# A change to a kernel

A Trainium2 kernel in raw Bass. Each change is traced through the code before it is run; then its result is given, and at the end why.

## The inputs

From the reference program:

~~~python
kernel_name = 'mk_metaformer_d2_conv_nhwc256_r4_5b2418'
~~~

The reference program's inputs, by name, type and shape:

~~~text
x: float32 [8, 56, 56, 64]
L0_conv_W: float32 [64, 64]
L0_ffn_gate_w: float32 [64, 16]
L0_ffn_gate_b: float32 [16]
L0_ffn_w1: float32 [16, 64, 128]
L0_ffn_w2: float32 [16, 64, 128]
L0_ffn_w3: float32 [16, 128, 64]
L1_conv_offset_w: float32 [3, 3, 64, 27]
L1_conv_offset_b: float32 [1, 1, 1, 27]
L1_conv_dcn_weight: float32 [64, 64, 3, 3]
L1_ffn_attention_mask: float32 [8, 1, 1, 1024]
L1_ffn_wr: float32 [64, 1]
L1_ffn_br: float32 [1]
L1_ffn_w1: float32 [64, 256]
L1_ffn_b1: float32 [256]
L1_ffn_w2: float32 [256, 64]
L1_ffn_b2: float32 [64]
~~~

## The kernel

This version passes the check below. Parts that the changes do not touch are left out, as marked.

~~~python
from contextlib import ExitStack
import numpy as np
import concourse.bass as bass
from concourse import mybir
ACT_STEPS = (1, 4, 7)
SAMPLE_STEPS = (0, 2, 3, 5, 6)
EVAC_STEPS = (1, 2, 4, 5)
ADD_STEP = 7
WEIGH_STEPS = (1, 3, 7)
def metaformer_kernel(nc, x, conv_w, gate_w, gate_b, w1, w2, w3, off_w, off_b, dcn_w, wr, br, f1, fb1, f2, fb2,
                      ident_in, grid_in, rank_in, pick_in, tri_in, bits_in, out):
    f32, f16, i32, u32 = mybir.dt.float32, mybir.dt.float16, mybir.dt.int32, mybir.dt.uint32
    ALU, ACT, AX = mybir.AluOpType, mybir.ActivationFunctionType, mybir.AxisListType
    B, H, W, C = x.shape
    N = H * W
    TP = 2 * W
    T = N // TP
    E, HID = w1.shape[0], w1.shape[2]
    FH = f1.shape[1]
    TAPS = 9
    CT = 4
    CW = CT * TP
    NCH = T // CT
    IW = 392
    JB = 4
    SPB = 2 * JB
    BPH = T // JB
    SPH = SPB * BPH
    SPI = 2 * SPH
    OC = 32
    SIDE = W + 2
    XS = 256.0
    KTOP = int(0.5 * N) - 1
    LNC_EPS, LNT_EPS = 1e-6, 1e-5
    MOE1, MOE2, GATE, OFF, FFN1, ROUTE = range(6)
    NW = 6
    ACT_N = len(ACT_STEPS)
    DVE_STEPS = tuple(u for u in range(SPB) if u not in ACT_STEPS)
    DVE_N = len(DVE_STEPS)
    table = nc.dram_tensor("corner_table", [SIDE * SIDE, 4 * C], f32).ap()
    x3_dram = nc.dram_tensor("x3_scratch", [B, N, C], f32).ap()
    yw_dram = nc.dram_tensor("yw_scratch", [B, N, C], f32).ap()
    ctx = ExitStack()
    with ctx:
        def sb(name, shape, dt=f32):
            return ctx.enter_context(nc.sbuf_tensor(name, shape, dt))
# ... lines 47 to 51 left out
        pick = sb("pick", [128, E * C], f16)
        zero16 = sb("zero16", [128, IW], f16)
        grid = sb("grid", [TP, T, 2 * TAPS])
        rank = sb("rank", [TP, E])
# ... lines 56 to 98 left out
        sq = work[0:TP, 4 * IW:8 * IW].rearrange("p (q b n) -> p q b n", q=2, b=2)
        silu = work[:, 0:2 * CW].rearrange("p (q n) -> p q n", q=2)
        hid = work[:, 2 * CW:6 * CW].rearrange("p (q n) -> p q n", q=4)
        xj = sb("xj", [TP, 2, JB, C])
# ... lines 103 to 112 left out
        index = sb("index", [TP, T * TAPS], u32)
        pool_cell = sb("pool_cell", [TP, 5])
        index_now = sb("index_now", [TP, 2, TAPS], u32)
        G = sb("G", [128, 2, 4 * TAPS * C])
# ... lines 117 to 132 left out
        PS = [ctx.enter_context(nc.psum_tensor(f"PS{i}", [128, 2, 512], f32)) for i in range(4)]
        S = [PS[0][:, 0, :], PS[0][:, 1, :], PS[1][:, 0, :], PS[1][:, 1, :]]
        Y0, Y1, D0, D1 = PS[2][:, 0, :], PS[2][:, 1, :], PS[3][:, 0, :], PS[3][:, 1, :]
        s = {n: ctx.enter_context(nc.semaphore(n)) for n in """
# ... lines 137 to 147 left out
        V, A, P, GP = nc.vector, nc.scalar, nc.tensor, nc.gpsimd
        block = ctx.enter_context(nc.Block())
        def bc(ap, axis, n):
            v = ap.unsqueeze(axis)
            shape = list(v.shape)
            shape[axis] = n
            return v.to_broadcast(shape)
        def tm_dram(t, k):
            return t[bass.ds(k, 1), :, :].rearrange("a (t p) c -> p (a t) c", p=TP)
        @block.sync
        def _(sp):
            x_flat = x.rearrange("b h w c -> b (h w) c")
            def load_x(k):
                sp.dma_start(xin[:, :, :], tm_dram(x_flat, k)).then_inc(s["x_loaded"], 16)
            def write_table(k):
                sp.wait_ge(s["geo_ln"], k + 1)
                for slot, (dy, dx) in enumerate(((1, 1), (1, 0), (0, 1), (0, 0))):
                    tv = table.rearrange("(y x) (s c) -> x y s c", x=SIDE, c=C)
                    for r in range(2):
                        dst = tv[dx:dx + W, dy + r:dy + r + H, slot, :].rearrange("x (t two) c -> x t two c", two=2)[:, :, 0, :]
                        sp.dma_start(dst, xln[r * W:(r + 1) * W, :, :]).then_inc(s["table_written"], 16)
            def back_stores(b):
                sp.wait_ge(s["skip_added"], b + 1)
                sp.dma_start(tm_dram(x3_dram, b), xB[:, :, :]).then_inc(s["x3_stored"], 16)
                sp.wait_ge(s["yw_done"], (b + 1) * NCH)
                sp.dma_start(tm_dram(yw_dram, b), yw[:, :, :]).then_inc(s["yw_stored"], 16)
            load_x(0)
            loads = [(ident[:, :], ident_in), (ident2[0:C, :], ident_in[0:C, 0:C]), (ident2[C:128, :], ident_in[0:C, 0:C]),
# ... lines 176 to 182 left out
                     (fb2r[:, :], fb2.to_broadcast([TP, C]))]
            with nc.allow_non_contiguous_dma(reason="small constants"):
                for dst, src in loads:
                    sp.dma_start(dst, src).then_inc(s["w_loaded"], 16)
# ... lines 187 to 190 left out
            sp.wait_ge(s["w_taken"], 1)
            with nc.allow_non_contiguous_dma(reason="small weights"):
                for h in range(2):
                    r = slice(h * C, (h + 1) * C)
# ... lines 195 to 208 left out
            def image(k, has_back, has_next):
                if has_next:
                    sp.wait_ge(s["x1_added"], 4 * (k + 1))
                    load_x(k + 1)
                if has_back:
                    back_stores(k - 1)
                write_table(k)
            image(0, False, True)
            with sp.Fori(1, B - 1) as k:
                image(k, True, True)
            image(B - 1, True, False)
            back_stores(B - 1)
            sp.wait_ge(s["x3_stored"], 16 * B)
# ... lines 222 to 229 left out
        def _(pool):
            for n in range(2):
                pool.wait_ge(s["amax_done"], n + 1)
                a, b = ((0, 2), (2, NW))[n]
                GP.partition_all_reduce(amax_all[:, a:b], amax[:, a:b], 128, bass.bass_isa.ReduceOp.max).then_inc(s["amax_red"], 1)
            def step(cell):
                GP.tensor_tensor(pool_cell[:, cell:cell + 1], pool_cell[:, 0:1], pool_cell[:, 0:1], ALU.add).then_inc(s["pool_step"], 1)
            def gather_tile(b, u, q, first=False):
                n = (b * T + u * 2 + q) * 3
                if not first:
                    pool.wait_ge(s["val_tr"], (b * T + u * 2 + (q - 1)) * 3)
                step(1 + q)
                GP.tensor_copy(index_now[:, q, :], index[:, bass.ds((u * 2 + q) * TAPS, TAPS)]).then_inc(s["pool_step"], 1)
                pool.wait_ge(s["pool_step"], n + 2)
                step(3 + q)
                for tap in range(TAPS):
                    GP.indirect_dma_start(G[0:TP, q, tap * 4 * C:(tap + 1) * 4 * C], None, table,
                                          bass.IndirectOffsetOnAxis(ap=index_now[:, q, tap:tap + 1], axis=0)).then_inc(gath[q], 16)
            GP.memset(pool_cell[:, :], 0.0).then_inc(s["cell_done"], 1)
            pool.wait_ge(s["cell_done"], 1)
            with pool.Fori(0, B) as b:
                pool.wait_ge(s["geo_done"], b + 1)
                pool.wait_ge(s["table_written"], (b + 1) * 128)
                for q in range(2):
                    gather_tile(b, 0, q, first=True)
                with pool.Fori(1, T // 2) as u:
                    for q in range(2):
                        gather_tile(b, u, q)
        @block.vector
        def _(dve):
            def step(ins):
                dve.drain()
                return ins
            red = lambda o, i, op=ALU.add: V.tensor_reduce(o, i, AX.X, op)
            def split_weights(h, l, src, col):
                V.tensor_scalar(h, src, wscale[:, col:col + 1], None, ALU.mult)
                dve.drain()
                V.scalar_tensor_tensor(l, src, wscale[:, col:col + 1], h, ALU.mult, ALU.subtract)
            def scales(a, b):
                V.tensor_scalar(amax_all[:, a:b], amax_all[:, a:b], 1e-30, None, ALU.max)
                dve.drain()
                V.tensor_scalar(descale[:, a:b].bitcast(i32), amax_all[:, a:b].bitcast(i32), 0x7F800000, None, ALU.bitwise_and)
                dve.drain()
                V.tensor_scalar(wscale[:, a:b].bitcast(i32), descale[:, a:b].bitcast(i32), -1.0, float(262 << 23), ALU.mult, ALU.add)
                dve.drain()
                V.tensor_scalar(descale[:, a:b], descale[:, a:b], 1.0 / (256.0 * XS), None, ALU.mult)
                dve.drain()
            def magnitudes(tensors):
                for col, src in tensors:
                    red(amax[:, col:col + 1], src, ALU.max)
                    red(amin[:, col:col + 1], src, ALU.min)
                dve.drain()
                for col, _src in tensors:
                    V.scalar_tensor_tensor(amax[:, col:col + 1], amin[:, col:col + 1], -1.0, amax[:, col:col + 1], ALU.mult, ALU.max)
# ... lines 284 to 317 left out
            V.memset(cnt16[:, :], 0.0).then_inc(s["const_done"], 1)
            def weigh(b, t, q, u, third):
                if third == 0:
                    dve.wait_ge(gath[q], b * (TAPS * 16 * T // 2) + (u + 1) * (TAPS * 16))
                n = 4 * TAPS // 3
                g = G[0:TP, q, :].rearrange("p (n c) -> p n c", c=C)[:, third * n:(third + 1) * n, :]
                w = corner_w[:, :, :].rearrange("p n s -> p (n s)")[:, bass.ds(t * (4 * TAPS) + third * n, n)]
                ins = V.tensor_tensor(g, g, bc(w, 2, C), ALU.mult)
                if third == 2:
                    ins.then_inc(s["weighted"], 1)
            def sample_add(b, t):
                dve.wait_ge(s["dcn_done"], b * T + t + 1)
                xt = xB[:, :, :].rearrange("p t c -> p (t c)")[:, bass.ds(t * C, C)]
                V.tensor_tensor(xt, xt, D0[0:TP, 448:448 + C], ALU.add)
            def layer_norm(src, eps, rounds):
                red(st[:, 0, :], src)
                dve.drain()
                V.tensor_scalar(st[:, 1, :], st[:, 0, :], 1.0 / C, None, ALU.mult)
                dve.drain()
                V.tensor_tensor(xln[:, :, :], src, bc(st[:, 1, :], 2, C), ALU.subtract)
# ... lines 338 to 347 left out
            def split_l(n, twice):
                dve.wait_ge(s["h_cast"], n + 1)
                if twice:
                    V.tensor_tensor(split[:, :, 2 * C:4 * C].rearrange("p t (a c) -> p t a c", a=2), bc(tmp[:, :, :], 2, 2),
                                    split[:, :, 0:2 * C].rearrange("p t (a c) -> p t a c", a=2), ALU.subtract).then_inc(s["split_done"], 1)
                else:
                    V.tensor_tensor(split[:, :, 2 * C:3 * C], tmp[:, :, :], split[:, :, C:2 * C], ALU.subtract).then_inc(s["split_done"], 1)
            def mixer_norm(k, r, n):
# ... lines 356 to 360 left out
                dve.drain()
                V.tensor_scalar(st[:, 3, :], st[:, 6, :], 1e-12, None, ALU.max).then_inc(s["var_done"], 1)
                dve.wait_ge(s["std_done"], r + 2)
                V.reciprocal(st[:, 5, :], st[:, 4, :])
                dve.drain()
                V.tensor_scalar(st[:, 5, :], st[:, 5, :], XS, None, ALU.mult)
                dve.drain()
                V.tensor_tensor(tmp[:, :, :], xln[:, :, :], bc(st[:, 5, :], 2, C), ALU.mult).then_inc(s["scaled"], 1)
                split_l(n, True)
            def norm_and_split(src, eps, r, n):
                layer_norm(src, eps, r)
                dve.drain()
                V.tensor_scalar(tmp[:, :, :], xln[:, :, :], XS, None, ALU.mult).then_inc(s["scaled"], 1)
                split_l(n, False)
            def mixer_body(g, half_no, tile, nxt):
                for u in range(SPB):
                    if u in DVE_STEPS:
                        dve.wait_ge(s["relu_done"], g + u + 1)
                        dve.wait_ge(s["mixed"], 2 * half_no + g + u + 1)
                        V.tensor_tensor(sq[:, u % 2], relu[:, u % 2], relu[:, u % 2], ALU.mult).then_inc(s["sq_dve"], 1)
                    if tile and u == ADD_STEP:
                        sample_add(*tile)
                    if nxt and u in WEIGH_STEPS:
                        weigh(*nxt, WEIGH_STEPS.index(u))
            def mixer(k, back):
                if back:
                    for third in range(3):
                        weigh(k - 1, 0, 0, 0, third)
                for half in range(2):
                    g0 = k * SPI + half * SPH
                    t0 = half * BPH
                    def body(j, n):
                        q = (t0 + n + 1) % 2
                        u = (j + (t0 + 1 - q)) // 2 if isinstance(j, int) else None
                        return q, u
                    with dve.Fori(0, BPH // 2) as bb:
                        for v in range(2):
                            j = bb * 2 + v
                            nt = t0 + v + 1
                            nxt = (k - 1, bb * 2 + nt, nt % 2, bb + nt // 2) if back else None
                            mixer_body(g0 + j * SPB, k * 2 + half, (k - 1, j + t0) if back else None, nxt)
                    j = BPH - 1
                    nt = t0 + j + 1
                    mixer_body(g0 + j * SPB, k * 2 + half, (k - 1, t0 + j) if back else None,
                               (k - 1, nt, nt % 2, nt // 2) if back else None)
                    for m in range(2):
                        dve.wait_ge(s["y_done"], k * 4 + half * 2 + m + 1)
                        r = slice(half * 14 + m * 7, half * 14 + m * 7 + 7)
                        V.tensor_tensor(x1[:, r, :], xin[:, r, :], S[m][0:TP, 0:7 * C].rearrange("p (t c) -> p t c", c=C),
                                        ALU.add).then_inc(s["x1_added"], 1)
            def gate(k):
# ... lines 412 to 416 left out
                def tt(o, a, b, op):
                    V.tensor_tensor(o, a, b, op)
                    dve.drain()
                def rd(o, a, op):
                    red(o, a, op)
                    dve.drain()
                def first_max(oh, top, src):
                    rd(top, src, ALU.max)
                    tt(oh, src, bc(top, 2, E), ALU.is_equal)
                    tt(c, oh, bc(rank[:, :], 1, T), ALU.mult)
                    rd(den, c, ALU.max)
                    tt(oh, c, bc(den, 2, E), ALU.is_equal)
                dve.wait_ge(s["logits_done"], k + 1)
                V.tensor_scalar(p, D0[0:TP, 0:T * E].rearrange("p (t e) -> p t e", e=E), descale[0:TP, GATE:GATE + 1], None, ALU.mult)
                dve.drain()
                tt(p, p, bc(gbias[:, :], 1, T), ALU.add)
# ... lines 433 to 451 left out
                dve.drain()
                V.tensor_scalar(disp[:, :, :], disp[:, :, :], XS, None, ALU.mult)
                dve.drain()
                V.tensor_copy(dsplit[:, :, 0:E], disp[:, :, :])
                dve.drain()
                V.tensor_tensor(dsplit[:, :, E:2 * E], disp[:, :, :], dsplit[:, :, 0:E], ALU.subtract).then_inc(s["disp_split"], 1)
            def experts_chunk(k, c, tiles, nexts):
                n0 = k * (NCH * E) + c * E
                p0 = k * (NCH * E // 2) + c * (E // 2)
                def scale_pair(p):
                    dve.wait_ge(s["share_ready"], p0 + p + 1)
                    dve.wait_ge(s["down_done"], p0 + p + 1)
                    V.tensor_tensor(scaled_y[:, p % 2, :], Y0[:, 0:CW], share[:, p % 2, :], ALU.mult).then_inc(s["scaled_done"], 1)
                for e in range(E):
                    dve.wait_ge(s["silu_done"], n0 + e + 1)
                    V.scalar_tensor_tensor(hid[:, e % 4, :], S[2 + e % 2][:, 0:CW], descale[:, MOE2:MOE2 + 1], silu[:, e % 2, :],
                                           ALU.mult, ALU.mult).then_inc(s["hid_done"], 1)
                    if e % 2 and e > 1:
                        scale_pair(e // 2 - 1)
                    if tiles and e % 8 == ADD_STEP:
                        sample_add(*tiles[e // 8])
                    if nexts and nexts[e // 8] and e % 8 in WEIGH_STEPS:
                        weigh(*nexts[e // 8], WEIGH_STEPS.index(e % 8))
                scale_pair(E // 2 - 1)
                dve.wait_ge(s["ytm_done"], k * NCH + c + 1)
                xt = x1[:, :, :].rearrange("p t c -> p (t c)")[:, bass.ds(c * (CT * C), CT * C)].rearrange("p (t c) -> p t c", t=CT)
                y = D1[0:TP, :].rearrange("p (t h c) -> p t h c", t=CT, h=2)
                V.tensor_tensor(xt, xt, y[:, :, 0, :], ALU.add)
                dve.drain()
                V.tensor_tensor(xt, xt, y[:, :, 1, :], ALU.add).then_inc(s["x2_added"], 1)
            def geometry(k, has_back):
                base = grid[:, :, :]
                v18 = lambda i: small[:, i, :].rearrange("p (t n) -> p t n", t=T)
                for g in range(2):
                    dve.wait_ge(s["om_tr"], k * 2 + g + 1)
                    nt = 4 if g == 0 else NCH - 4
                    V.tensor_scalar(om[:, 16 * g:16 * g + CT * nt, :].rearrange("p (g s) o -> p g s o", s=CT),
                                    S[2 + g][0:TP, :].rearrange("p (s g o) -> p g s o", s=CT, o=OC)[:, 0:nt],
                                    descale[0:TP, OFF:OFF + 1], None, ALU.mult)
                dve.drain()
                V.tensor_tensor(om[:, :, 0:27], om[:, :, 0:27], bc(obias[:, :], 1, T), ALU.add).then_inc(s["mask_in"], 1)
# ... lines 493 to 510 left out
                dve.drain()
                V.tensor_copy(index[:, :], small[:, 4, 0:T * TAPS])
                dve.drain()
                dve.wait_ge(s["mask_out"], k + 1)
# ... lines 515 to 528 left out
            def ffn(b, r, n):
                dve.drain()
                norm_and_split(xB[:, :, :], LNT_EPS, r, n)
                V.tensor_tensor(xB[:, :, :], xB[:, :, :], xln[:, :, :], ALU.add).then_inc(s["skip_added"], 1)
                dve.wait_ge(s["route_done"], b + 1)
                w = w_all[:, :, :].rearrange("p b t -> p (b t)")[:, bass.ds(b * T, T)]
                V.tensor_scalar(w, D0[0:TP, 0:T], descale[0:TP, ROUTE:ROUTE + 1], brc[:, 0:1], ALU.mult, ALU.add).then_inc(s["route_taken"], 1)
                dve.wait_ge(s["route_taken"], b + 1)
                for c in range(NCH):
                    dve.wait_ge(s["fdown_done"], b * NCH + c + 1)
                    o = yw[:, c * CT:(c + 1) * CT, :]
                    V.tensor_tensor(o, (Y0, Y1)[c % 2][0:TP, 0:CT * C].rearrange("p (t c) -> p t c", c=C), bc(fb2r[:, :], 1, CT), ALU.add)
                    dve.drain()
                    wc = w_all[:, :, :].rearrange("p b t -> p (b t)")[:, bass.ds(b * T + c * CT, CT)]
                    V.tensor_tensor(o, o, bc(wc, 2, C), ALU.mult).then_inc(s["yw_done"], 1)
            def image(k, back):
# ... lines 545 to 550 left out
                gate(k)
                def chunk(c, last):
                    tiles = [(k - 1, c * 2 + 14 + i) for i in range(2)] if back else None
                    nexts = [(k - 1, c * 2 + 15, 1, c + 7), None if last else (k - 1, c * 2 + 16, 0, c + 8)] if back else None
                    experts_chunk(k, c, tiles, nexts)
                with dve.Fori(0, NCH - 1) as c:
                    chunk(c, False)
                chunk(NCH - 1, True)
# ... lines 559 to 564 left out
                dve.drain()
                V.tensor_scalar(tmp[:, :, :], xln[:, :, :], XS, None, ALU.mult).then_inc(s["scaled"], 1)
                V.memset(cnt16[:, :], 0.0).then_inc(s["geo_ln"], 1)
                split_l(n0 + 2 + (1 if back else 0), False)
# ... lines 569 to 581 left out
            def count(n, src):
                with nc.allow_low_precision("counts up to T are exact in float16"):
                    red(cnt16[:, :], src)
                dve.drain()
                V.memset(kf[:, 6, :], 0.0).then_inc(s["count_in"], 1)
                dve.wait_ge(s["count_done"], n + 1)
# ... lines 588 to 592 left out
            count(0, hit)
            V.tensor_scalar(got, D0[0:TP, 0:B], float(KTOP), None, ALU.is_ge)
            dve.drain()
            V.tensor_scalar(sgn, got, 2.0, -1.0, ALU.mult, ALU.add)
            V.tensor_scalar(kth, got, float(KTOP - (N - KTOP + 1)), float(N - KTOP + 1), ALU.mult, ALU.add)
            dve.drain()
            V.tensor_tensor(key, w_all[:, :, :], bc(sgn, 2, T), ALU.mult)
            with dve.Fori(0, 31) as i:
                bit = bits[:, bass.ds(i, 1)].to_broadcast([TP, B])
                dve.drain()
# ... lines 603 to 652 left out
        def _(act):
            def sqrt_round(r):
                act.wait_ge(s["var_done"], r + 1)
                A.activation(st[:, 4, :], st[:, 3, :], ACT.Sqrt).then_inc(s["std_done"], 1)
            def cast_h(n, twice):
                act.wait_ge(s["scaled"], n + 1)
                if twice:
                    A.activation(split[:, :, 0:2 * C].rearrange("p t (a c) -> p t a c", a=2), bc(tmp[:, :, :], 2, 2),
                                 ACT.Copy).then_inc(s["h_cast"], 1)
                else:
                    A.activation(split[:, :, C:2 * C], tmp[:, :, :], ACT.Copy).then_inc(s["h_cast"], 1)
            def sample_evac(b, t, stage):
                if stage < 3:
                    act.wait_ge(s["val_tr"], (b * T + t) * 3 + stage + 1)
                    A.activation(val_cm[:, stage * 3 * TP:(stage + 1) * 3 * TP], D0[:, 0:3 * TP], ACT.Copy).then_inc(s["val_ready"], 1)
                else:
                    act.wait_ge(s["conv_done"], b * T + t + 1)
                    A.activation(dcn_cm[:, :], D0[:, 0:TP], ACT.Copy).then_inc(s["conv_ready"], 1)
            def stage_sources(par, j0):
                A.activation(xj[:, par, :, :].rearrange("p j c -> p (j c)"),
                             xln[:, :, :].rearrange("p t c -> p (t c)")[:, bass.ds(j0 * C, JB * C)], ACT.Copy).then_inc(s["xj_ready"], 1)
            def relu_step(s_no, u):
                act.wait_ge(s["sim_done"], s_no + 1)
                A.activation(relu[:, u % 2], PS[u % 2][0:TP, :, 0:IW], ACT.Relu).then_inc(s["relu_done"], 1)
            def mixer_body(g, body_no, half_no, tile, first, last):
                for u in range(SPB):
                    if u + 1 < SPB or not last:
                        v = (u - 1) % SPB
                        no = body_no + (0 if u else -1)
                        if not (first and u == 0):
                            if v in DVE_STEPS:
                                act.wait_ge(s["sq_dve"], no * DVE_N + DVE_STEPS.index(v) + 1)
                            else:
                                act.wait_ge(s["sq_act"], no * ACT_N + ACT_STEPS.index(v) + 1)
                        relu_step(g + u + 1, u + 1)
                    if u in ACT_STEPS:
                        act.wait_ge(s["relu_done"], g + u + 1)
                        act.wait_ge(s["mixed"], 2 * half_no + g + u + 1)
                        A.activation(sq[:, u % 2], relu[:, u % 2], ACT.Square).then_inc(s["sq_act"], 1)
                    if tile and u in EVAC_STEPS:
                        sample_evac(*tile, EVAC_STEPS.index(u))
            def mixer(k, back):
                for half in range(2):
                    g0 = k * SPI + half * SPH
                    hn = k * 2 + half
                    stage_sources(0, 0)
                    relu_step(g0, 0)
                    def body(j, v, first, last):
                        if not last:
                            act.wait_ge(s["mixed"], 2 * (hn + 1) + g0 + j * SPB)
                            stage_sources(1 - v, (j + 1) * JB)
                        mixer_body(g0 + j * SPB, hn * BPH + j, hn, (k - 1, j + half * BPH) if back else None, first, last)
                    for j in range(2):
                        body(j, j, j == 0, False)
                    with act.Fori(1, BPH // 2) as bb:
                        for v in range(2):
                            body(bb * 2 + v, v, False, False)
                    body(BPH - 1, (BPH - 1) % 2, False, True)
                    act.wait_ge(s["mixed"], 2 * (hn + 1) + g0 + SPH)
                    for blk in range(4):
                        r = (blk % 2) * C
                        ins = A.activation(z_cm[:, blk * IW:(blk + 1) * IW], (Y0, Y1)[blk // 2][r:r + C, 0:IW], ACT.Copy,
                                           scale=1.0 / XS ** 4)
                    ins.then_inc(s["z_ready"], 1)
            def experts_chunk(k, c, tiles):
                n0 = k * (NCH * E) + c * E
                p0 = k * (NCH * E // 2) + c * (E // 2)
                for e in range(E):
                    act.wait_ge(s["up_done"], n0 + e + 1)
                    A.activation(silu[:, e % 2, :], S[e % 2][:, 0:CW], ACT.Silu, scale=descale[:, MOE1:MOE1 + 1]).then_inc(s["silu_done"], 1)
                    if e % 2 == 0:
                        act.wait_ge(s["share_done"], p0 + e // 2 + 1)
                        A.activation(share[:, e // 2 % 2, :], Y1[:, 0:CW], ACT.Copy, scale=1.0 / XS).then_inc(s["share_ready"], 1)
                    if tiles and e % 8 in EVAC_STEPS:
                        sample_evac(*tiles[e // 8], EVAC_STEPS.index(e % 8))
            def ffn(b):
                for c in range(NCH):
                    for m in range(2):
                        act.wait_ge(s["fup_done"], b * (2 * NCH) + 2 * c + m + 1)
                        A.activation(hid[:, (2 * c + m) % 4, :], S[(2 * c + m) % 4][:, 0:CW], ACT.Gelu_apprx_tanh,
                                     bias=fb1c[:, m:m + 1], scale=descale[:, FFN1:FFN1 + 1]).then_inc(s["gelu_done"], 1)
            def evac_tr(n, dsts):
                for i, dst in enumerate(dsts):
                    act.wait_ge(s["tr_done"], n + i + 1)
                    A.activation(dst, S[i % 4][:, 0:CW] if len(dst.shape) == 2 else
                                 S[i % 4][:, 0:CW].rearrange("p (y x) -> p y x", x=W), ACT.Copy).then_inc(s["tr_cm"], 1)
            def image(k, back):
# ... lines 740 to 743 left out
                sqrt_round(r0 + 1)
                cast_h(n0, True)
                with act.Fori(0, NCH) as c:
                    for i, dst in enumerate((xn_hl, xn_hh, xn_ll)):
                        act.wait_ge(s["tr_done"], tr0 + c * 3 + i + 1)
# ... lines 749 to 755 left out
                for c in range(NCH):
                    act.wait_ge(s["disp_tr"], k * NCH + c + 1)
                    A.activation(dT[0:2 * E, c * CW:(c + 1) * CW], S[c % 4][0:2 * E, 0:CW], ACT.Copy).then_inc(s["disp_cm"], 1)
                with act.Fori(0, NCH) as c:
                    experts_chunk(k, c, [(k - 1, c * 2 + 14 + q) for q in range(2)] if back else None)
                if back:
                    sqrt_round(r0 + 3)
# ... lines 763 to 777 left out
            image(0, False)
            with act.Fori(1, B) as k:
                image(k, True)
            with act.Fori(0, T) as t:
                for n in range(4):
                    sample_evac(B - 1, t, n)
            sqrt_round(5 * B - 1)
            cast_h(4 * B - 1, False)
# ... lines 786 to 794 left out
        def _(pe):
            START = "start"
            def mm(o, a, b, start=True, stop=True):
                return P.matmul(o, a, b, start=start, stop=stop, skip_group_check=True)
            def transpose_tile(o, t, kind):
                c0 = {"hl": C, "hh": 0, "ll": 2 * C}[kind]
                return mm(o, split[:, :, :].rearrange("p t c -> p (t c)")[:, bass.ds(t * (4 * C) + c0, 2 * C)], ident16[:, :])
            def transpose_all(n):
                for c in range(NCH):
                    if c >= 4:
                        pe.wait_ge(s["tr_cm"], n + c - 3)
                    for i in range(CT):
                        ins = transpose_tile(S[c % 4][:, i * TP:(i + 1) * TP], c * CT + i, "hl")
                    ins.then_inc(s["tr_done"], 1)
            def sample(b, t, q, stage):
                n = b * T + t
                if stage < 3:
                    if stage == 0:
                        pe.wait_ge(s["weighted"], n + 1)
                    else:
                        pe.wait_ge(s["val_ready"], n * 3 + stage)
                    for i in range(3):
                        tap = 3 * stage + i
                        for pair in range(2):
                            c0 = (tap * 4 + pair * 2) * C
                            ins = P.matmul(D0[:, i * TP:(i + 1) * TP], G[0:TP, q, c0:c0 + 2 * C], ident[0:TP, 0:TP],
                                           start=i == 0 and pair == 0, stop=pair == 1, is_transpose=True, skip_group_check=True)
                    ins.then_inc(s["val_tr"], 1)
                if stage == 3:
                    pe.wait_ge(s["val_ready"], n * 3 + 3)
                    for tap in range(TAPS):
                        h = tap % 2
                        ins = mm(D0[h * C:(h + 1) * C, 0:TP], dcn[:, tap, :], val_cm[:, tap * TP:(tap + 1) * TP], tap < 2, tap > 6)
                    ins.then_inc(s["conv_done"], 1)
                if stage == 4:
                    pe.wait_ge(s["conv_ready"], n + 1)
                    mm(D0[0:TP, 448:448 + C], dcn_cm[:, :], ident2[:, :]).then_inc(s["dcn_done"], 1)
            def sims(j, i0, u):
                for b in range(2):
                    i = i0 + (u % 2 * 2 + b) * IW
                    o = PS[u % 2][0:TP, b, 0:IW]
                    mm(o, xn_hh[:, bass.ds(j * TP, TP)], xn_hl[:, i:i + IW], True, False)
                    ins = mm(o, xn_ll[:, bass.ds(j * TP, TP)], xn_hl[:, i:i + IW], False, True)
                ins.then_inc(s["sim_done"], 1)
            def mixer_body(i0, j0, par, g, na, nd, xn, last, tile):
                a = d = 0
                pe.wait_ge(s["xj_ready"], xn + 1)
                for u in range(SPB):
                    if not (last and u >= SPB - 2):
                        pe.wait_ge(s["relu_done"], g + u + 1)
                        sims(j0 + (u + 2) // 2, i0, u)
                    if tile and u in SAMPLE_STEPS:
                        sample(*tile, SAMPLE_STEPS.index(u))
                    if u in ACT_STEPS:
                        a += 1
                        pe.wait_ge(s["sq_act"], na + a)
                    else:
                        d += 1
                        pe.wait_ge(s["sq_dve"], nd + d)
                    for b in range(2):
                        ins = mm((Y0, Y1)[u % 2][b * C:(b + 1) * C, 0:IW], xj[:, par, u // 2, :], sq[:, u % 2, b], False, False)
                    ins.then_inc(s["mixed"], 1)
            def mixer(k, back):
                for half in range(2):
                    i0 = half * 4 * IW
                    hn = k * 2 + half
                    g0 = k * SPI + half * SPH
                    if half:
                        pe.wait_ge(s["x1_added"], k * 4 + 2)
                    sims(0, i0, 0)
                    sims(0, i0, 1)
                    if half:
                        pe.wait_ge(s["z_ready"], k * 2 + half)
                    for y in (Y0, Y1):
                        mm(y[:, 0:IW], zero16[:, 0:128], zero16[:, 0:IW], True, False).then_inc(s["mixed"], 1)
                    def body(j, v, last):
                        n = hn * BPH + j
                        t = j + half * BPH
                        mixer_body(i0, j * JB, v % 2, g0 + j * SPB, n * ACT_N, n * DVE_N, n, last,
                                   (k - 1, t, (v + half * BPH) % 2) if back else None)
                    with pe.Fori(0, BPH // 2) as bb:
                        for v in range(2):
                            body(bb * 2 + v, v, False)
                    body(BPH - 1, BPH - 1, True)
                    pe.wait_ge(s["z_ready"], k * 2 + half + 1)
                    for m in range(2):
                        for t in range(7):
                            c0 = (m * 7 + t) * TP
                            ins = mm(S[m][0:TP, t * C:(t + 1) * C], z_cm[:, c0:c0 + TP], w_mix[:, :])
                        ins.then_inc(s["y_done"], 1)
            def experts_chunk(k, c, tiles, last):
                n0 = k * (NCH * E) + c * E
                p0 = k * (NCH * E // 2) + c * (E // 2)
                def up(e, c):
                    cols = bass.ds(c * CW, CW)
                    for h, l, o in ((w1h, w1l, S[e % 2]), (w2h, w2l, S[2 + e % 2])):
                        mm(o[:, 0:CW], h[:, e * HID:(e + 1) * HID], xn_hl[:, cols], True, False)
                        ins = mm(o[:, 0:CW], l[:, e * HID:(e + 1) * HID], xn_hl[:, cols], False, True)
                    ins.then_inc(s["up_done"], 1)
                def spread(p, c):
                    mm(Y1[:, 0:CW], pick[:, p * 128:(p + 1) * 128], dT[:, bass.ds(c * CW, CW)]).then_inc(s["share_done"], 1)
                def collect(p):
                    for t in range(CT):
                        ins = P.matmul(D1[0:TP, t * 128:(t + 1) * 128], scaled_y[:, p % 2, t * TP:(t + 1) * TP], ident[:, :],
                                       start=p == 0 and t == 0, stop=p == E // 2 - 1, is_transpose=True, skip_group_check=True)
                    return ins
                if tiles is START:
                    spread(0, c)
                    up(0, c)
                    up(1, c)
                    return
                for e in range(E):
                    pe.wait_ge(s["hid_done"], n0 + e + 1)
                    if e + 2 < E:
                        up(e + 2, c)
                    if tiles and e % 8 in SAMPLE_STEPS:
                        sample(*tiles[e // 8], SAMPLE_STEPS.index(e % 8))
                    if e % 2:
                        p = e // 2
                        if p:
                            pe.wait_ge(s["scaled_done"], p0 + p)
                        for b in range(2):
                            f = e - 1 + b
                            ins = mm(Y0[b * C:(b + 1) * C, 0:CW], w3s[:, f, :], hid[:, f % 4, :], True, True)
                        ins.then_inc(s["down_done"], 1)
                        pe.wait_ge(s["share_ready"], p0 + p + 1)
                        if p + 1 < E // 2:
                            spread(p + 1, c)
                        if p:
                            if p == 1:
                                if isinstance(k, int) and isinstance(c, int) and k * NCH + c == 0:
                                    pass
                                elif isinstance(k, int) and k == 0:
                                    pe.wait_ge(s["x2_added"], c)
                                else:
                                    pe.wait_ge(s["x2_added"], k * NCH + c)
                            collect(p - 1)
                if not last:
                    spread(0, c + 1)
                    up(0, c + 1)
                pe.wait_ge(s["scaled_done"], p0 + E // 2)
                collect(E // 2 - 1).then_inc(s["ytm_done"], 1)
                if not last:
                    up(1, c + 1)
            def ffn(b):
                for t in range(T):
                    for w in (wrh, wrl):
                        ins = mm(D0[0:TP, t:t + 1], xn_hl[:, t * TP:(t + 1) * TP], w[:, 0:1], w is wrh, w is wrl)
                ins.then_inc(s["route_done"], 1)
                def up(c):
                    for m in range(2):
                        o = S[(2 * c + m) % 4][:, 0:CW]
                        mm(o, f1h[:, m * 128:(m + 1) * 128], xn_hl[:, c * CW:(c + 1) * CW], True, False)
                        mm(o, f1l[:, m * 128:(m + 1) * 128], xn_hl[:, c * CW:(c + 1) * CW], False, True).then_inc(s["fup_done"], 1)
                up(0)
                for c in range(NCH):
                    if c >= 1 and c + 1 < NCH:
                        pe.wait_ge(s["gelu_done"], b * (2 * NCH) + 2 * c)
                    if c + 1 < NCH:
                        up(c + 1)
                    if c >= 2:
                        pe.wait_ge(s["yw_done"], b * NCH + c - 1)
                    pe.wait_ge(s["gelu_done"], b * (2 * NCH) + 2 * c + 2)
                    for t in range(CT):
                        for m in range(2):
                            ins = mm((Y0, Y1)[c % 2][0:TP, t * C:(t + 1) * C], hid[:, (2 * c + m) % 4, t * TP:(t + 1) * TP],
                                     f2s[:, m, :], m == 0, m == 1)
                    ins.then_inc(s["fdown_done"], 1)
            def image(k, back):
                n0 = 4 * k - (1 if back else 0)
                tr0 = k * (6 * NCH) - (NCH if back else 0)
                def stacks(c, first=False):
                    pe.wait_ge(s["split_done"], n0 + 1)
                    for i, kind in enumerate(("hl", "hh", "ll")):
                        if not first:
                            pe.wait_ge(s["tr_cm"], tr0 + c * 3 + (i - 2))
                        for n in range(CT):
                            ins = transpose_tile(S[i][:, n * TP:(n + 1) * TP], c * CT + n, kind)
                        ins.then_inc(s["tr_done"], 1)
                stacks(0, True)
                with pe.Fori(1, NCH) as c:
                    stacks(c)
                pe.wait_ge(s["tr_cm"], tr0 + 3 * NCH)
# ... lines 978 to 981 left out
                for t in range(T):
                    for w in (gateh, gatel):
                        ins = mm(D0[0:TP, t * E:(t + 1) * E], xn_hl[:, t * TP:(t + 1) * TP], w[:, :], w is gateh, w is gatel)
                ins.then_inc(s["logits_done"], 1)
                pe.wait_ge(s["disp_split"], k + 1)
                for c in range(NCH):
                    if c >= 4:
                        pe.wait_ge(s["disp_cm"], k * NCH + c - 3)
                    for i in range(CT):
                        ins = mm(S[c % 4][0:2 * E, i * TP:(i + 1) * TP], dsplit[:, c * CT + i, :], ident16[:, :])
                    ins.then_inc(s["disp_tr"], 1)
                pe.wait_ge(s["disp_cm"], (k + 1) * NCH)
                experts_chunk(k, 0, START, False)
                def chunk(c, last):
                    experts_chunk(k, c, [(k - 1, c * 2 + 14 + q, q) for q in range(2)] if back else None, last)
                if back:
# ... lines 998 to 1042 left out
            def count_tokens():
                return mm(D0[0:TP, 0:B], ones16[:, :], cnt16[:, :]).then_inc(s["count_done"], 1)
            pe.wait_ge(s["count_in"], 1)
            count_tokens()
# ... lines 1047 to 1050 left out
            mm(D0[0:TP, 0:B * T], tri16[:, :], eq16[:, :])
            mm(D1[0:TP, 0:B * T], ones16[:, :], eq16[:, :]).then_inc(s["tie_done"], 1)
def kernel(**inputs):
    import numpy as _np
# ... lines 1055 to 1058 left out
    B, H, W, C = a["x"].shape
    T, TP, E = H // 2, 2 * W, a["L0_ffn_w1"].shape[0]
# ... lines 1061 to 1067 left out
    arrays = {
# ... lines 1069 to 1075 left out
        "rank_in": _np.tile(_np.arange(E, 0, -1, dtype=_np.float32), (TP, 1)), "pick_in": pick.reshape(2 * E, E * C),
        "tri_in": _np.triu(_np.ones((TP, TP), _np.float32), 1),
        "bits_in": _np.tile((2.0 ** _np.arange(30, -1, -1)).astype(_np.float32), (TP, 1)),
    }
    nc = _bacc.Bacc("TRN2", target_bir_lowering=False, num_devices=1)
    args = {n: nc.dram_tensor(n, v.shape, _mybir.dt.from_np(v.dtype), kind="ExternalInput").ap() for n, v in arrays.items()}
    out = nc.dram_tensor("out", (B, H, W, C), _mybir.dt.float32, kind="ExternalOutput").ap()
# ... lines 1083 to 1086 left out
~~~

## The check

Each version is built for the chip and then run in the instruction-level simulator with its race detector on. The run must end, and the outputs must be finite and agree with the reference within bounds. A version can fail by a data race, a semaphore race, a deadlock, NaN or inf, wrong values, a read of memory that it has not written, or a refusal by the build. The simulator fills memory that was never written with NaN and refuses most reads of bytes that still belong to an earlier tile.

## Change 1, to the kernel above

~~~diff
--- before.py
+++ after.py
@@ -2,11 +2,9 @@
 import numpy as np
 import concourse.bass as bass
 from concourse import mybir
-ACT_STEPS = (1, 4, 7)
-SAMPLE_STEPS = (0, 2, 3, 5, 6)
-EVAC_STEPS = (1, 2, 4, 5)
-ADD_STEP = 7
-WEIGH_STEPS = (1, 3, 7)
+ACT_STEPS = (0, 3, 6)
+MIX_SAMPLE, MIX_EVAC, MIX_ADD, MIX_WEIGH = (0, 2, 3, 5, 6), (1, 2, 4, 5), 7, (1, 3, 7)
+MOE_SAMPLE, MOE_EVAC, MOE_ADD, MOE_WEIGH = (0, 1, 3, 4, 6), (2, 4, 5, 7), 7, (1, 3, 7)
 def metaformer_kernel(nc, x, conv_w, gate_w, gate_b, w1, w2, w3, off_w, off_b, dcn_w, wr, br, f1, fb1, f2, fb2,
                       ident_in, grid_in, rank_in, pick_in, tri_in, bits_in, out):
     f32, f16, i32, u32 = mybir.dt.float32, mybir.dt.float16, mybir.dt.int32, mybir.dt.uint32
@@ -257,9 +255,6 @@
                         gather_tile(b, u, q)
         @block.vector
         def _(dve):
-            def step(ins):
-                dve.drain()
-                return ins
             red = lambda o, i, op=ALU.add: V.tensor_reduce(o, i, AX.X, op)
             def split_weights(h, l, src, col):
                 V.tensor_scalar(h, src, wscale[:, col:col + 1], None, ALU.mult)
@@ -378,10 +373,10 @@
                         dve.wait_ge(s["relu_done"], g + u + 1)
                         dve.wait_ge(s["mixed"], 2 * half_no + g + u + 1)
                         V.tensor_tensor(sq[:, u % 2], relu[:, u % 2], relu[:, u % 2], ALU.mult).then_inc(s["sq_dve"], 1)
-                    if tile and u == ADD_STEP:
+                    if tile and u == MIX_ADD:
                         sample_add(*tile)
-                    if nxt and u in WEIGH_STEPS:
-                        weigh(*nxt, WEIGH_STEPS.index(u))
+                    if nxt and u in MIX_WEIGH:
+                        weigh(*nxt, MIX_WEIGH.index(u))
             def mixer(k, back):
                 if back:
                     for third in range(3):
@@ -389,10 +384,6 @@
                 for half in range(2):
                     g0 = k * SPI + half * SPH
                     t0 = half * BPH
-                    def body(j, n):
-                        q = (t0 + n + 1) % 2
-                        u = (j + (t0 + 1 - q)) // 2 if isinstance(j, int) else None
-                        return q, u
                     with dve.Fori(0, BPH // 2) as bb:
                         for v in range(2):
                             j = bb * 2 + v
@@ -468,10 +459,10 @@
                                            ALU.mult, ALU.mult).then_inc(s["hid_done"], 1)
                     if e % 2 and e > 1:
                         scale_pair(e // 2 - 1)
-                    if tiles and e % 8 == ADD_STEP:
+                    if tiles and e % 8 == MOE_ADD:
                         sample_add(*tiles[e // 8])
-                    if nexts and nexts[e // 8] and e % 8 in WEIGH_STEPS:
-                        weigh(*nexts[e // 8], WEIGH_STEPS.index(e % 8))
+                    if nexts and nexts[e // 8] and e % 8 in MOE_WEIGH:
+                        weigh(*nexts[e // 8], MOE_WEIGH.index(e % 8))
                 scale_pair(E // 2 - 1)
                 dve.wait_ge(s["ytm_done"], k * NCH + c + 1)
                 xt = x1[:, :, :].rearrange("p t c -> p (t c)")[:, bass.ds(c * (CT * C), CT * C)].rearrange("p (t c) -> p t c", t=CT)
@@ -674,7 +665,7 @@
             def relu_step(s_no, u):
                 act.wait_ge(s["sim_done"], s_no + 1)
                 A.activation(relu[:, u % 2], PS[u % 2][0:TP, :, 0:IW], ACT.Relu).then_inc(s["relu_done"], 1)
-            def mixer_body(g, body_no, half_no, tile, first, last):
+            def mixer_body(g, body_no, half_no, tile, first, last, next_sources):
                 for u in range(SPB):
                     if u + 1 < SPB or not last:
                         v = (u - 1) % SPB
@@ -689,8 +680,11 @@
                         act.wait_ge(s["relu_done"], g + u + 1)
                         act.wait_ge(s["mixed"], 2 * half_no + g + u + 1)
                         A.activation(sq[:, u % 2], relu[:, u % 2], ACT.Square).then_inc(s["sq_act"], 1)
-                    if tile and u in EVAC_STEPS:
-                        sample_evac(*tile, EVAC_STEPS.index(u))
+                    if tile and u in MIX_EVAC:
+                        sample_evac(*tile, MIX_EVAC.index(u))
+                    if u == SPB - 2 and not last:
+                        act.wait_ge(s["mixed"], 2 * (half_no + 1) + g)
+                        stage_sources(*next_sources)
             def mixer(k, back):
                 for half in range(2):
                     g0 = k * SPI + half * SPH
@@ -698,10 +692,8 @@
                     stage_sources(0, 0)
                     relu_step(g0, 0)
                     def body(j, v, first, last):
-                        if not last:
-                            act.wait_ge(s["mixed"], 2 * (hn + 1) + g0 + j * SPB)
-                            stage_sources(1 - v, (j + 1) * JB)
-                        mixer_body(g0 + j * SPB, hn * BPH + j, hn, (k - 1, j + half * BPH) if back else None, first, last)
+                        mixer_body(g0 + j * SPB, hn * BPH + j, hn, (k - 1, j + half * BPH) if back else None, first, last,
+                                   (1 - v, (j + 1) * JB))
                     for j in range(2):
                         body(j, j, j == 0, False)
                     with act.Fori(1, BPH // 2) as bb:
@@ -723,8 +715,8 @@
                     if e % 2 == 0:
                         act.wait_ge(s["share_done"], p0 + e // 2 + 1)
                         A.activation(share[:, e // 2 % 2, :], Y1[:, 0:CW], ACT.Copy, scale=1.0 / XS).then_inc(s["share_ready"], 1)
-                    if tiles and e % 8 in EVAC_STEPS:
-                        sample_evac(*tiles[e // 8], EVAC_STEPS.index(e % 8))
+                    if tiles and e % 8 in MOE_EVAC:
+                        sample_evac(*tiles[e // 8], MOE_EVAC.index(e % 8))
             def ffn(b):
                 for c in range(NCH):
                     for m in range(2):
@@ -836,24 +828,29 @@
                     mm(o, xn_hh[:, bass.ds(j * TP, TP)], xn_hl[:, i:i + IW], True, False)
                     ins = mm(o, xn_ll[:, bass.ds(j * TP, TP)], xn_hl[:, i:i + IW], False, True)
                 ins.then_inc(s["sim_done"], 1)
-            def mixer_body(i0, j0, par, g, na, nd, xn, last, tile):
-                a = d = 0
-                pe.wait_ge(s["xj_ready"], xn + 1)
+            def mix(u, par, body_no):
+                if u in ACT_STEPS:
+                    pe.wait_ge(s["sq_act"], body_no * ACT_N + ACT_STEPS.index(u) + 1)
+                else:
+                    pe.wait_ge(s["sq_dve"], body_no * DVE_N + DVE_STEPS.index(u) + 1)
+                for b in range(2):
+                    ins = mm((Y0, Y1)[u % 2][b * C:(b + 1) * C, 0:IW], xj[:, par, u // 2, :], sq[:, u % 2, b], False, False)
+                ins.then_inc(s["mixed"], 1)
+            def mixer_body(i0, j0, par, g, body_no, first, last, tile):
                 for u in range(SPB):
                     if not (last and u >= SPB - 2):
                         pe.wait_ge(s["relu_done"], g + u + 1)
                         sims(j0 + (u + 2) // 2, i0, u)
-                    if tile and u in SAMPLE_STEPS:
-                        sample(*tile, SAMPLE_STEPS.index(u))
-                    if u in ACT_STEPS:
-                        a += 1
-                        pe.wait_ge(s["sq_act"], na + a)
-                    else:
-                        d += 1
-                        pe.wait_ge(s["sq_dve"], nd + d)
-                    for b in range(2):
-                        ins = mm((Y0, Y1)[u % 2][b * C:(b + 1) * C, 0:IW], xj[:, par, u // 2, :], sq[:, u % 2, b], False, False)
-                    ins.then_inc(s["mixed"], 1)
+                    if tile and u in MIX_SAMPLE:
+                        sample(*tile, MIX_SAMPLE.index(u))
+                    if u:
+                        mix(u - 1, par, body_no)
+                    elif not first:
+                        mix(SPB - 1, 1 - par, body_no - 1)
+                    if u == 0:
+                        pe.wait_ge(s["xj_ready"], body_no + 1)
+                if last:
+                    mix(SPB - 1, par, body_no)
             def mixer(k, back):
                 for half in range(2):
                     i0 = half * 4 * IW
@@ -867,15 +864,16 @@
                         pe.wait_ge(s["z_ready"], k * 2 + half)
                     for y in (Y0, Y1):
                         mm(y[:, 0:IW], zero16[:, 0:128], zero16[:, 0:IW], True, False).then_inc(s["mixed"], 1)
-                    def body(j, v, last):
-                        n = hn * BPH + j
+                    def body(j, v, first, last):
                         t = j + half * BPH
-                        mixer_body(i0, j * JB, v % 2, g0 + j * SPB, n * ACT_N, n * DVE_N, n, last,
+                        mixer_body(i0, j * JB, v % 2, g0 + j * SPB, hn * BPH + j, first, last,
                                    (k - 1, t, (v + half * BPH) % 2) if back else None)
-                    with pe.Fori(0, BPH // 2) as bb:
+                    for j in range(2):
+                        body(j, j, j == 0, False)
+                    with pe.Fori(1, BPH // 2) as bb:
                         for v in range(2):
-                            body(bb * 2 + v, v, False)
-                    body(BPH - 1, BPH - 1, True)
+                            body(bb * 2 + v, v, False, False)
+                    body(BPH - 1, BPH - 1, False, True)
                     pe.wait_ge(s["z_ready"], k * 2 + half + 1)
                     for m in range(2):
                         for t in range(7):
@@ -907,8 +905,8 @@
                     pe.wait_ge(s["hid_done"], n0 + e + 1)
                     if e + 2 < E:
                         up(e + 2, c)
-                    if tiles and e % 8 in SAMPLE_STEPS:
-                        sample(*tiles[e // 8], SAMPLE_STEPS.index(e % 8))
+                    if tiles and e % 8 in MOE_SAMPLE:
+                        sample(*tiles[e // 8], MOE_SAMPLE.index(e % 8))
                     if e % 2:
                         p = e // 2
                         if p:
~~~

### Trace

1. The diff, hunk by hunk.
 - Constants: `ACT_STEPS` goes from (1, 4, 7) to (0, 3, 6). The sample, evac, add and weigh tuples split into MIX_* and MOE_* sets.
 - DVE: the unused `step` and the nested `body` go. The mixer uses MIX_ADD/MIX_WEIGH and the experts use MOE_ADD/MOE_WEIGH (buffers G, xB, D0; semaphores gath, weighted, dcn_done).
 - ACT mixer: `stage_sources` moves from the head of a body to u == 6 (xj, xln, mixed, xj_ready). Evacs follow MIX_EVAC.
 - ACT experts: evacs follow MOE_EVAC (val_cm, dcn_cm, D0, val_tr, val_ready, conv_done, conv_ready).
 - PE mixer: `mix` is delayed by one step (sq, xj, Y0/Y1, sq_act, sq_dve, mixed), and the first two bodies are peeled off the loop.
 - PE experts: samples follow MOE_SAMPLE (G, D0, weighted, val_ready, conv_ready, val_tr).

2. Sizes. IW = 392 and two halves of 4*IW columns give N = 3136, so W = 56, TP = 112, T = 28, NCH = 7, BPH = 7, SPB = 8, SPH = 56. The chunk code uses `tiles[e // 8]` with two tiles, so E = 16. DVE_STEPS becomes (1, 2, 4, 5, 7), with DVE_N = 5 and ACT_N = 3, the same counts as before.

3. Does any name dangle? `ADD_STEP`, `WEIGH_STEPS`, `EVAC_STEPS` and `SAMPLE_STEPS` are replaced at every printed use. Of the removed DVE helpers, the printed mixer loop calls neither. Uses in omitted lines cannot be seen.

4. Are squares overwritten before PE reads them? The square of step u waits `2 * half_no + g + u + 1`. After a half's two zeroing matmuls `mixed` stands at 2*(hn+1)+g0, so the wait equals that base plus u-1 steps, which covers mix(u-2). With hn = 0, g = 0, u = 2 the value is 3: two zeroings and mix(0). `sq` has two slots, so step 2 overwrites step 0 after its mix has completed. The delayed mix changes when the count arrives, not what it counts.

5. Are the relu slots and similarity banks safe? `relu_step(g + u + 1, u + 1)` waits for the square of v = u-1. At u = 0 of body 1, v = 7 is a DVE step, and the wait is `sq_dve` >= 0*5 + 4 + 1 = 5, the full first body. PE's sims for step u+2 wait `relu_done` >= g+u+1, so bank pair PS[u % 2] has been read. Both hold.

6. xj, first trips. At a half's start `stage_sources(0, 0)` fills xj[0]. In body 0, ACT at u = 6 waits `mixed` >= 2*(hn+1)+g, already met, and fills xj[1]. In body 1 at u = 6 it waits for all 8 mixes of body 0. PE performs mix(7) of body 0 at u = 0 of body 1 with `1 - par` = 0, and only then may ACT rewrite xj[0]. The wait `xj_ready` >= body_no + 1 stands before the first mix of the new body, at u = 1. On the last trip, body 6 has par 6 % 2 = 0, and body 5 staged `1 - v` = 0. The final `if last: mix(SPB - 1, par, body_no)` completes 56 mixes, which ACT awaits before reading Y0/Y1.

7. Can the delayed mixer deadlock with sampling? ACT's square 3 needs mix(1), issued by PE at u = 2 after sample stage 1. That stage needs the evac at ACT u = 1, which is earlier. ACT's square 6 needs mix(4), at PE u = 5 after stage 3, which needs the evac at ACT u = 4. DVE's `sample_add` at u = 7 needs dcn_done from PE u = 6, whose stage 4 needs the evac at ACT u = 5. Every dependency points backward, so no cycle forms in this part.

8. Experts, with the new tuples MOE_SAMPLE (0, 1, 3, 4, 6) and MOE_EVAC (2, 4, 5, 7). Take an image with `back` set, chunk c, tile number n = (k-1)*28 + c*2 + 14.
 - PE at e = 0: waits hid_done, issues `up(2)`, then sample stage 0, raising `val_tr` to n*3+1.
 - PE at e = 1: waits hid_done n0+2, issues `up(3)`, then sample stage 1, which runs `pe.wait_ge(s["val_ready"], n * 3 + stage)`, that is n*3+1.
 - Only `sample_evac` at stage 0 raises `val_ready` to n*3+1, and `MOE_EVAC.index(2)` = 0 puts it in ACT's e = 2.

9. Can ACT reach that evac? At e = 2 it first waits `up_done` >= n0+3, met by `up(2)`, and runs the silu. Then e % 2 == 0 applies: `act.wait_ge(s["share_done"], p0 + e // 2 + 1)`, that is p0+2. The evac stands after this wait in the same stream.

10. Who raises `share_done` to p0+2? `spread(0, c)` comes from START or from the preceding chunk's tail and gives p0+1. Each chunk spreads eight times in all (p0 counts E//2 = 8 per chunk), so no surplus carries over. The next is `spread(p + 1, c)` with p = 0, inside `if e % 2:` at PE e = 1. It stands after the sample in that iteration.

11. So PE at e = 1 waits for ACT's evac at e = 2, and ACT at e = 2 waits for PE's spread at e = 1. Could another increment free either? `val_ready` rises only in `sample_evac`, three per tile in tile order, and stands at n*3 here. `share_done` rises only in `spread`. The Trainium skill's architecture page says each engine has its own instruction stream and synchronizes only through semaphores, so neither stream can skip past its wait. The old tuples had stage 1 at PE e = 2 against the evac at ACT e = 1, with no such loop.

12. Is it reached? Image 0 has `back` False, so `tiles` is None and its experts run through. The `Fori(1, B - 1)` images and the last call use `back` True, so the first chunk of the second image meets it. DVE then stops too, at `share_ready` in `scale_pair(1)` or earlier. The omitted lines of `image`, gate and geometry cannot add an increment between these adjacent printed instructions.

13. Weighing. The mixer rewrite holds by its counts: no race or wrong slot is found there. The MOE schedule closes a cycle of two waits on every timing, in the first image that samples during the experts. Forecast: the run stops with PE waiting on `val_ready` and ACT on `share_done`.

Verdict before the run: it deadlocks (chance of passing: 2 in 100).

### Result

The version deadlocked.

~~~text
DeadlockException: Deadlock detected!
simulate(): machine quiescent with 28 timeline(s) still parked — deadlock:
  core 0 I-10232: parked on SemWait { wait: SyncWait { sync_type: semaphore, id: 168, ant_name: Some("skip_added"), wait_mode: sem_ge_reg, wait_value: None, wait_reg: Some("SP_SP___fori_102_i_snap_105") }, receive_overhead_ns: 0 }
  core 0 I-1651: parked on SemWait { wait: SyncWait { sync_type: semaphore, id: 133, ant_name: Some("silu_done"), wait_mode: sem_ge_reg, wait_value: None, wait_reg: Some("DVE_tmp_1648") }, receive_overhead_ns: 7 }
  core 0 I-288: parked on SemWait { wait: SyncWait { sync_type: semaphore, id: 157, ant_name: Some("val_tr"), wait_mode: sem_ge_reg, wait_value: None, wait_reg: Some("Pool_tmp_285") }, receive_overhead_ns: 35 }
  core 0 I-4494: parked on SemWait { wait: SyncWait { sync_type: semaphore, id: 135, ant_name: Some("share_done"), wait_mode: sem_ge_reg, wait_value: None, wait_reg: Some("Activation_tmp_4491") }, receive_overhead_ns: 8 }
  core 0 I-8946: parked on SemWait { wait: SyncWait { sync_type: semaphore, id: 158, ant_name: Some("val_ready"), wait_mode: sem_ge_reg, wait_value: None, wait_reg: Some("PE_tmp_8943") }, receive_overhead_ns: 29 }
[cut]
~~~

## Trying a fix

Steps 8 to 11 found this fault: PE is parked on `val_ready`, ACT on `share_done`. Evac 1 at ACT step 4 repeats it against sample stage 2 at PE step 3. Both evacuations need earlier odd steps; moving them keeps the new sample tuple.

~~~diff
--- before.py
+++ after.py
@@ -5,5 +5,5 @@
 ACT_STEPS = (0, 3, 6)
 MIX_SAMPLE, MIX_EVAC, MIX_ADD, MIX_WEIGH = (0, 2, 3, 5, 6), (1, 2, 4, 5), 7, (1, 3, 7)
-MOE_SAMPLE, MOE_EVAC, MOE_ADD, MOE_WEIGH = (0, 1, 3, 4, 6), (2, 4, 5, 7), 7, (1, 3, 7)
+MOE_SAMPLE, MOE_EVAC, MOE_ADD, MOE_WEIGH = (0, 1, 3, 4, 6), (1, 3, 5, 7), 7, (1, 3, 7)
 def metaformer_kernel(nc, x, conv_w, gate_w, gate_b, w1, w2, w3, off_w, off_b, dcn_w, wr, br, f1, fb1, f2, fb2,
                       ident_in, grid_in, rank_in, pick_in, tri_in, bits_in, out):
~~~

ACT reaches the evacuations at steps 1, 3, 5 and 7 with `up` and `spread` work that PE issues before sample stages 1, 2, 3 and 4. Each evacuation also follows the silu that lets PE reach the sample it drains. Counts per tile and D0 handoffs stay the same. The remaining risk is a race in the delayed mixer or a fault in left-out lines, which the deadlock may have hidden; the printed mixer counts close. Chance of passing: 91 in 100.

The patched version passed the check.

The pass confirms the patched schedule and agrees with the trace's mixer counts; the patched version was not run on a chip. It cures the fault, giving up two of the change's evacuation slots, 2 and 4 of `MOE_EVAC`, and keeping `MOE_SAMPLE`. "Both evacuations need earlier odd steps" is false: by the printed waits, even steps 0 and 2 would also break the cycles, which no run tested.

## Why change 1 failed

Two streams deadlock when each one's wait stands before the work that would meet the other's wait. The original kernel has the same order of share wait and evacuation; its tuples protected it, with evacuation 0 at ACT e = 1 and stage 1 at PE e = 2. The rule comes from the code; the Trainium skill's architecture page adds that engines synchronize only through semaphores, so a chip would hang too (not run).

The trace in hindsight. The forecast was right. Steps 8 to 11 decide it, and their numbers recount.

Step 12 rests on a loop of another engine: it takes the sampling images from "The `Fori(1, B - 1)` images and the last call", but that loop is printed for the sync engine only. ACT has `act.Fori(1, B)`, and the loop calling PE's `image` is left out. The conclusion stands.

Its DVE stop, "at `share_ready` in `scale_pair(1)` or earlier", is loose: the message shows `silu_done`, likely at e = 3.

Step 2's E = 16 is inferred from the two tiles. The patched version passing supports steps 4 to 7 on the mixer.

To carry over. When a retimed schedule moves a wait in one engine's step list, check the order of waits on both engines, inside each iteration and across neighbouring ones: a value produced after another wait must not be needed before the increment that meets that wait.
